# A change to a kernel

A Trainium2 kernel in raw Bass. Each change is traced through the code before it is run; then its result is given, and at the end why.

## The inputs

From the reference program:

~~~python
kernel_name = 'mk_seq_postln_d2_jaxref_r8_29ec37'
~~~

The reference program's inputs, by name, type and shape:

~~~text
L0_attn_resid_pre: float32 [8, 256, 128]
L0_attn_W_Q: float32 [16, 128, 64]
L0_attn_b_Q: float32 [16, 64]
L0_attn_W_K: float32 [16, 128, 64]
L0_attn_b_K: float32 [16, 64]
L0_attn_W_V: float32 [16, 128, 64]
L0_attn_b_V: float32 [16, 64]
L0_attn_W_O: float32 [16, 64, 128]
L0_attn_b_O: float32 [128]
L0_attn_ln1_w: float32 [128]
L0_attn_ln1_b: float32 [128]
L0_attn_ln2_w: float32 [128]
L0_attn_ln2_b: float32 [128]
L0_ffn_Wr: float32 [128, 16]
L0_ffn_br: float32 [16]
L0_ffn_W1: float32 [16, 128, 256]
L0_ffn_b1: float32 [16, 256]
L0_ffn_W2: float32 [16, 256, 128]
L0_ffn_b2: float32 [16, 128]
L1_attn_W1: float32 [1, 128]
L1_attn_b1: float32 [128]
L1_attn_W2: float32 [256, 128]
L1_ffn_wqkv: float32 [2, 128, 1536]
L1_ffn_q_scale: float32 [2, 64]
L1_ffn_k_scale: float32 [2, 64]
L1_ffn_wo: float32 [2, 512, 128]
L1_ffn_ln_g: float32 [2, 128]
L1_ffn_ln_b: float32 [2, 128]
L1_ffn_w1: float32 [2, 128, 682]
L1_ffn_b1: float32 [2, 682]
L1_ffn_w2: float32 [2, 341, 128]
L1_ffn_b2: float32 [2, 128]
~~~

## The kernel

This version passes the check below. Parts that the changes do not touch are left out, as marked.

~~~python
import concourse.bass as bass
from concourse import mybir
from contextlib import ExitStack
F32 = mybir.dt.float32
BF16 = mybir.dt.bfloat16
I32 = mybir.dt.int32
ALU = mybir.AluOpType
ACT = mybir.ActivationFunctionType
AX = mybir.AxisListType
P = 128
D = 128
B, S = 8, 256
TB = S // P
NT = B * TB
CH = 4
NC = NT // CH
EPS = 1e-5
H0, DH = 16, 64
PAIRS0 = H0 // 2
SLOTS = B * PAIRS0
# ... lines 21 to 26 stand in the diff
HID = 341
FCH = [(0, 128), (128, 128), (256, HID - 256)]
SCRATCH = 11264
NEG = -1e30
R_BQ, R_BK, R_BV, R_BO, R_LN1W, R_LN1B, R_CB1 = 0, 8, 16, 24, 25, 26, 27
R_B1, R_LV = 28, 60
LV = 8
FREE = 1
def build_program(nc, A, out):
    with ExitStack() as ctx:
        def sb(name, shape, dt=F32):
            return ctx.enter_context(nc.sbuf_tensor(name, shape, dt))
        def sem(name):
            return ctx.enter_context(nc.semaphore(name))
        psum = ctx.enter_context(nc.psum_tensor("psum", [P, 8, 512], F32))
        def bank(k):
            return psum[:, k, :]
        ident = sb("ident", [P, P])
        identb = sb("identb", [P, P], BF16)
        causal = sb("causal", [P, P])
        band0 = sb("band0", [P, 2, P], BF16)
        band1 = sb("band1", [P, 2, 192], BF16)
        shift = sb("shift", [P, P])
# ... lines 50 to 55 stand in the diff
        bo_all = sb("bo_all", [P, D])
        w_qkv0 = sb("w_qkv0", [P, PAIRS0, WCOLS])
        w_o0 = sb("w_o0", [P, PAIRS0, D])
        ln2w = sb("ln2w", [P, D])
        ln2b = sb("ln2b", [P, D])
        w_r = sb("w_r", [P, NE])
        br = sb("br", [P, NE])
        b2e = sb("b2e", [NE, D])
        w1c = sb("w1c", [P, D])
        w2c = sb("w2c", [P, 2, D])
        wqkv1 = sb("wqkv1", [P, 3 * INNER])
        wo1 = sb("wo1", [P, PAIRS1, D])
        wf1 = sb("wf1", [P, 2 * HID])
        wf2 = sb("wf2", [P, 3, D])
# ... lines 70 to 74 left out
        stream = sb("stream", [P, 3 * NT, D])
        x3 = stream[:, 0:NT, :]
        acc = stream[:, NT:2 * NT, :]
        x0 = stream[:, 2 * NT:3 * NT, :]
        x5 = x0
        big = sb("big", [P, SLOTS * S])
# ... lines 81 to 96 left out
        def from_big(*dims):
            return carve(0, dims)
        def from_scratch(*dims):
            return carve(1, dims)
        xT = sb("xT", [P, NT * P])
        comb = sb("comb", [P, NT, NE])
# ... lines 103 to 106 left out
        x_in = sem("x_in")
        w_in = sem("w_in")
        rows_zero = sem("rows_zero")
        rows_in = [sem(f"rows_in{i}") for i in range(2)]
        qkv_in, wo_in, bias_in = sem("qkv_in"), sem("wo_in"), sem("bias_in")
        const_ready = sem("const_ready")
        vec_ps = sem("vec_ps")
        vec_ready = sem("vec_ready")
        bo_ps = sem("bo_ps")
        phase_done = sem("phase_done")
# ... lines 117 to 123 left out
        a_var, a_rstd, a_xn, a_tr, a_xt = (sem(f"a_{n}") for n in ("var", "rstd", "xn", "tr", "xt"))
        xn = x3
        bv_wide = acc[:, 0:PAIRS0, :]
        bv_ready = sem("bv_ready")
        bo_ready = sem("bo_ready")
# ... lines 129 to 131 left out
        kZ = [from_scratch(2, S) for i in range(2)]
        vS = [from_scratch(TB, P) for i in range(2)]
        pr = [from_scratch(TB, 2, S) for i in range(2)]
        pt = [from_scratch(TB * S) for i in range(2)]
        mx = from_scratch(4)
# ... lines 137 to 142 stand in the diff
                                    "pt0", "pt1", "z", "zsb"))
        def score_bank(s, t):
            return bank(2 * s + t)
        def slot_live(g):
            return not isinstance(g, int) or 0 <= g < SLOTS
        def later(count):
            return not isinstance(count, int) or count > 0
        def run_slots(eng, slot):
            full = (2, SLOTS - 4)
            for g in range(-3, full[0]):
                slot(g, g % 2, g // 2)
            with eng.Fori(0, (full[1] - full[0]) // 2) as i:
                for s in range(2):
                    slot(i * 2 + (full[0] + s), s, i + full[0] // 2)
            for g in range(full[1], SLOTS):
                slot(g, g % 2, g // 2)
        at[1] = 0
        mid = [from_scratch(CH, D) for i in range(2)]
        uC = [from_scratch(CH, D) for i in range(2)]
        lg = from_scratch(NT, NE)
        ex = from_scratch(NT, NE)
        rmax = from_scratch(NT)
        rsum = from_scratch(NT)
        m8 = from_scratch(NT, 8)
        top2 = from_scratch(NT, 8)
# ... lines 168 to 183 stand in the diff
        x2 = [from_big(TB, D) for _ in range(4)]
        sqj = two(from_big, TB, D)
        ssq = two(from_big, TB)
        mq = two(from_big, TB)
        rn = two(from_big, TB)
        nrm = two(from_big, TB, D)
        xnT = [from_big(2 * S) for _ in range(4)]
        rel = two(from_big, TB * S)
        zb = two(from_big, S)
        az = two(from_big, S)
        sp = two(from_big, S)
        (e_var, e_rstd, e_x2, e_ssq, e_mq, e_rn, e_nrm, e_xnps, e_xn, e_sim, e_rel, e_ctr, e_zb, e_log, e_sp,
         e_o, e_y, e_yvar, e_yrstd, e_x3) = (sem(f"e_{n}") for n in (
# ... lines 197 to 204 left out
        v1 = two(from_big, TB, INNER)
        sq1 = two(from_big, INNER)
        t1 = two(from_big, INNER)
        t2 = two(from_big, INNER)
        qk = [two(from_big, 2 * INNER) for _ in range(2)]
        q1T = two(from_big, PAIRS1, S)
        k1Z = two(from_big, PAIRS1, 2, S)
# ... lines 212 to 231 left out
        (f_xc, f_xT, f_hT, f_qk, f_sq, f_rot, f_add, f_ss, f_rk, f_kn, f_rq, f_rq8, f_vps, f_v, f_tr, f_trs,
         f_s, f_nb, f_e, f_p, f_t, f_pt0, f_pt1, f_z, f_zsb, f_wo, f_xm, f_sh, f_var, f_rstd, f_hn,
         f_h2ps, f_h2, f_g, f_a, f_gl, f_hg, f_w2, f_x, f_zero, f_wqk, f_wv, f_wwo, f_wf1, f_wf2) = (
             sem(f"f_{n}") for n in (
# ... lines 236 to 238 left out
        layer_in = sem("layer_in")
        h_var, h_rstd, h_out = sem("h_var"), sem("h_rstd"), sem("h_out")
# ... lines 241 to 262 left out
        def run_steps(eng, step, after=None):
# ... lines 264 to 276 left out
        out_sem = sem("out_sem")
# ... lines 278 to 280 left out
        def _(sp_):
            sp_.dma_start(x0[:], A["L0_attn_resid_pre"].rearrange("b (t p) d -> p (b t) d", p=P)).then_inc(x_in, 16)
# ... lines 283 to 285 left out
            for r, name in ((R_BQ, "Q"), (R_BK, "K"), (R_BV, "V")):
                sp_.dma_start(vrows[0][r:r + PAIRS0, :], A[f"L0_attn_b_{name}"].rearrange("(a two) k -> a (two k)", two=2)
                              ).then_inc(rows_in[0], 16)
            for j, name in enumerate("QKV"):
                for h in range(2):
                    o = j * P + h * DH
                    sp_.dma_start(w_qkv0[:, :, o:o + DH],
                                  A[f"L0_attn_W_{name}"].rearrange("(a two) d k -> two d a k", two=2)[h]).then_inc(qkv_in, 16)
            sp_.dma_start(w_o0[:], A["L0_attn_W_O"].rearrange("h k d -> (h k) d").rearrange("(a p) d -> p a d", p=P)
                          ).then_inc(wo_in, 16)
            sp_.dma_start(bo_all[:], A["L0_attn_b_O"].partition_broadcast(P)).then_inc(bias_in, 16)
# ... lines 297 to 322 stand in the diff
            sp_.wait_ge(layer_in, 32)
            n_in = [32]
            def second(dst, src_):
                sp_.dma_start(dst, src_).then_inc(layer_in, 16)
                n_in[0] += 16
            for ready in (f_wqk, f_wv, f_wwo, f_wf1, f_wf2):
                sp_.sem_inc(ready, B)
# ... lines 330 to 333 left out
            sp_.sem_inc(f_wqk, B)
# ... lines 335 to 337 left out
            sp_.sem_inc(f_wv, B)
# ... lines 339 to 341 left out
            sp_.sem_inc(f_wwo, B)
            sp_.wait_ge(f_hg, B)
            second(lv[:], vec[:, R_LV + LV:R_LV + 2 * LV])
            layer1_load(second, 1, ("f1",))
            sp_.wait_ge(layer_in, n_in[0])
            sp_.sem_inc(f_wf1, B)
# ... lines 348 to 350 left out
            sp_.sem_inc(f_wf2, B)
# ... lines 352 to 357 left out
        def _(pool):
            pool.memset(mhalf[:], -0.5)
            pool.memset(onecol[:], 1.0)
            pool.memset(ident[:], 0.0)
# ... lines 362 to 367 left out
            pool.affine_select(out=ident[:], in_=ident[:], compare_op=ALU.not_equal, fill=1.0, base=0,
                               pattern=[[-1, P]], channel_multiplier=1)
            pool.affine_select(out=causal[:], in_=causal[:], compare_op=ALU.is_ge, fill=0.0, base=0,
                               pattern=[[-1, P]], channel_multiplier=1)
            pool.affine_select(out=band0[:], in_=band0[:], compare_op=ALU.is_ge, fill=NEG, base=0,
                               pattern=[[0, 2], [-1, P]], channel_multiplier=1)
            pool.affine_select(out=band1[:], in_=band1[:], compare_op=ALU.is_ge, fill=NEG, base=WIN,
                               pattern=[[0, 2], [-1, 192]], channel_multiplier=1)
            pool.affine_select(out=shift[:], in_=shift[:], compare_op=ALU.not_equal, fill=1.0, base=1,
                               pattern=[[-1, P]], channel_multiplier=1)
            pool.affine_select(out=carry[:], in_=carry[:], compare_op=ALU.not_equal, fill=1.0,
                               base=-(P - 1), pattern=[[-1, P]], channel_multiplier=1)
            pool.drain()
            pool.affine_select(out=band0[:], in_=band0[:], compare_op=ALU.is_ge, fill=NEG, base=WIN,
                               pattern=[[0, 2], [1, P]], channel_multiplier=-1)
# ... lines 383 to 388 stand in the diff
                pool.tensor_tensor(rstd[:, c, :], ve[:, c, :], mhalf[:, 0:CH], ALU.pow).then_inc(a_rstd, 1)
            end_phase(pool, 1)
            for s in range(2):
                pool.memset(kZ[s][64:P, 0, :], 0.0)
                pool.memset(kZ[s][0:64, 1, :], 0.0)
            pool.drain().then_inc(b_zero, 1)
            def rows(r, n, src, w=P):
                pool.dma_start(vrows[1][r:r + n, 0:w], src).then_inc(rows_in[1], 16)
            rows(R_B1, NE * KE, A["L0_ffn_b1"].rearrange("e (k p) -> (e k) p", p=P))
            for la in range(LAYERS):
                rows(R_LV + LV * la, 1, A["L1_ffn_ln_g"][la:la + 1, :])
                rows(R_LV + LV * la + 1, 1, A["L1_ffn_ln_b"][la:la + 1, :])
                for half in range(2):
                    for c, (o, w) in enumerate(FCH):
                        rows(R_LV + LV * la + 2 + 3 * half + c, 1,
                             A["L1_ffn_b1"][la:la + 1, half * HID + o:half * HID + o + w], w)
            def load(dst, src):
                pool.dma_start(dst, src).then_inc(w_in, 16)
            load(ln2w[:], A["L0_attn_ln2_w"].partition_broadcast(P))
            load(w_r[:], A["L0_ffn_Wr"])
            load(br[:], A["L0_ffn_br"].partition_broadcast(P))
            load(b2e[:], A["L0_ffn_b2"])
            load(w1c[:], A["L1_attn_W1"].rearrange("a d -> (a d)").partition_broadcast(P))
            load(w2c[:], A["L1_attn_W2"].rearrange("(a p) d -> p a d", p=P))
            load(tab[:], A["tables"].rearrange("j (t p) k -> p j t k", p=P))
            for j, name in enumerate(("q", "k")):
                load(qks[:, j], A[f"L1_ffn_{name}_scale"].rearrange("a b -> (a b)").partition_broadcast(P)
# ... lines 416 to 419 left out
            pool.tensor_tensor(x3, x0, bo_all[:].unsqueeze(1).to_broadcast([P, NT, D]), ALU.add)
            pool.drain()
            pool.tensor_tensor(x0, x0, ln2b[:].unsqueeze(1).to_broadcast([P, NT, D]), ALU.add)
            pool.drain().then_inc(c_x0, 1)
            end_phase(pool, 2)
            pool.memset(top2[:], -1.0)
# ... lines 426 to 429 left out
            for q in range(NC + 1):
                if q < NC:
                    pool.wait_ge(c_mid, q + 1)
                    pool.tensor_tensor(uC[q % 2], mid[q % 2], x0[:, q * CH:(q + 1) * CH, :], ALU.add).then_inc(c_u, 1)
                    pool.wait_ge(c_var, c_count(q, 0))
                    ln_rstd(q, 0)
# ... lines 436 to 445 stand in the diff
                pool.tensor_tensor(rstd[:, b % 2, 0:TB], ve[:, b % 2, 0:TB], mhalf[:, 0:TB], ALU.pow).then_inc(e_rstd, 1)
            def inverse_norm0(b):
                pool.wait_ge(e_mq, b + 1)
                pool.tensor_tensor(rn[b % 2][:], mq[b % 2][:], mhalf[:, 0:TB], ALU.pow).then_inc(e_rn, 1)
# ... lines 450 to 471 left out
            def copy_x(m):
# ... lines 473 to 476 left out
                pool.tensor_copy(xc[:], stream[:, bass.ds(m * TB, TB), :]).then_inc(f_xc, 1)
            def add_rot(m, s, i):
# ... lines 479 to 482 left out
                pool.tensor_tensor(qk[s][t][:, j * INNER:(j + 1) * INNER], t1[i % 2], t2[i % 2],
                                   ALU.add).then_inc(f_add, 1)
# ... lines 485 to 490 left out
            def scale_keys(m, s):
                pool.drain()
                for t in range(TB):
                    kk = qk[s][t][:, INNER:].rearrange("p (h k) -> p h k", h=H1)
                    last = pool.tensor_tensor(kk, kk, rqk[:, t, H1:].unsqueeze(2).to_broadcast([P, H1, DH]), ALU.mult)
                last.then_inc(f_kn, 1)
# ... lines 497 to 518 left out
        def _(act):
# ... lines 520 to 524 left out
            act.activation(bv_wide, vec[:, R_BV:R_BV + PAIRS0].unsqueeze(2).to_broadcast([P, PAIRS0, P]),
                           ACT.Copy).then_inc(bv_ready, 1)
# ... lines 527 to 531 left out
            act.wait_ge(b_zero, 2)
            def qk_out(g, s):
# ... lines 534 to 537 left out
                act.activation(kZ[s][0:64, 0, :], bank(6)[0:64, S:2 * S], ACT.Identity,
                               bias=wst[s][0:64, 3 * P + 1:3 * P + 2])
                act.activation(kZ[s][64:P, 1, :], bank(6)[64:P, S:2 * S], ACT.Identity,
                               bias=wst[s][64:P, 3 * P + 1:3 * P + 2]).then_inc(b_qksb, 1)
            def expo(g, s, t):
# ... lines 543 to 545 left out
                for h in range(2):
                    last = act.activation(pr[s][:, t, h, :], score_bank(s, t)[:, h * S:(h + 1) * S], ACT.Exp,
                                          bias=nb[s][:, 2 * t + h:2 * t + h + 1], scale=DH ** -0.5,
                                          accum_out=sm[s][:, 2 * t + h:2 * t + h + 1])
                last.then_inc(b_e, 1)
            def probs_out(g):
# ... lines 552 to 554 left out
                act.activation(pt[0][:], bank(4), ACT.Copy).then_inc(b_pt0, 1)
            def z_out(g):
                act.wait_ge(b_z, g + 1)
                apart(act)
                act.activation(zT[:, g, :], bank(4)[:, 0:S], ACT.Copy).then_inc(b_zsb, 1)
            def slot(g, s, h):
                if slot_live(g): probs_out(g)
                if slot_live(g + 1): expo(g + 1, 1 - s, 0)
                if slot_live(g + 1): expo(g + 1, 1 - s, 1)
                if slot_live(g): z_out(g)
                if slot_live(g + 3): qk_out(g + 3, 1 - s)
            run_slots(act, slot)
# ... lines 567 to 600 stand in the diff
                act.wait_ge(e_x2, b + 1)
                for t in range(TB):
                    last = act.activation(sqj[b % 2][:, t, :], x2[b % 4][:, t, :], ACT.Square,
                                          accum_out=ssq[b % 2][:, t:t + 1])
                last.then_inc(e_ssq, 1)
            def turned_out0(b):
# ... lines 607 to 609 left out
                act.activation(xnT[b % 4][:], bank(b % 2), ACT.Copy).then_inc(e_xn, 1)
# ... lines 611 to 613 left out
            def counter_out(b):
# ... lines 615 to 618 left out
                act.activation(z, bank(4 + b % 2)[:, 0:S], ACT.Identity, bias=vec[:, R_CB1:R_CB1 + 1])
# ... lines 620 to 624 left out
                act.activation(a, a, ACT.Ln, bias=onecol[:]).then_inc(e_log, 1)
# ... lines 626 to 633 left out
            def shift_in(m, s):
# ... lines 635 to 638 left out
                act.activation(hT[s][64:P, 1:S], bank(5)[64:P, 0:S - 1], ACT.Copy).then_inc(f_hT, 1)
# ... lines 640 to 644 left out
            def value_out(m, s, t):
# ... lines 646 to 648 left out
                act.activation(v1[s][:, t, :], bank(4 + t), ACT.Copy).then_inc(f_v, 1)
            def turned_out(m, s, u):
# ... lines 651 to 655 left out
                if u % 2:
                    act.activation(q1T[s][:, a:a + 2, :], src, ACT.Copy).then_inc(f_trs, 1)
                else:
                    act.activation(k1Z[s][0:64, a:a + 2, 0, :], src[0:64], ACT.Copy)
                    act.activation(k1Z[s][64:P, a:a + 2, 1, :], src[64:P], ACT.Copy).then_inc(f_trs, 1)
            def expo(m, s, a):
# ... lines 662 to 665 left out
                for t in range(TB):
                    for h in range(2):
# ... lines 668 to 671 left out
                        last = act.activation(o, src, ACT.Exp, bias=nb1[k][:, t, h:h + 1],
                                              scale=rq8[s][:, t, 2 * a + h:2 * a + h + 1],
                                              accum_out=sm1[k][:, t, h:h + 1])
                last.then_inc(f_e, 1)
            def probs_out(m, a):
                act.wait_ge(f_t, m * 4 + a + 1)
                act.activation(pt1[0][:], bank(2)[:, 0:3 * P], ACT.Copy).then_inc(f_pt0, 1)
            def z_out(m, s, a):
# ... lines 680 to 682 left out
                act.activation(oT1[s][:, a, :], bank(2)[:, 0:S], ACT.Copy).then_inc(f_zsb, 1)
            def normed_out(m):
                act.wait_ge(f_wf1, m + 1)
                act.wait_ge(f_h2ps, m + 1)
                act.activation(h2T[:], bank(6)[:, 0:S], ACT.Identity,
                               scale=lv[:, 0:1], bias=lv[:, 1:2]).then_inc(f_h2, 1)
            def gelus(m):
# ... lines 690 to 692 left out
                for c, (o, w) in enumerate(FCH):
                    last = act.activation(gl[0:w, c, :], hidden_bank(1, c), ACT.Gelu, bias=lv[0:w, 5 + c:6 + c])
                last.then_inc(f_gl, 1)
# ... lines 696 to 723 left out
        def _(pe):
            pe.wait_ge(const_ready, 1)
            pe.wait_ge(rows_in[0], 16 * N_ROWS[0])
            pe.transpose(bank(7)[:, 0:P], vrows[0][:], ident[:]).then_inc(vec_ps, 1)
# ... lines 728 to 739 left out
            pe.wait_ge(b_zero, 2)
            def project(g, s, turn):
                pe.wait_ge(staged[s], (turn + 1) * 32)
# ... lines 743 to 788 left out
            def attn_out0(c):
                if c >= 2:
                    pe.wait_ge(c_mid, c - 1)
                else:
                    pe.wait_ge((b_qksb, b_vsb)[c], SLOTS)
# ... lines 794 to 799 left out
                mm.then_inc(c_o, 1)
# ... lines 801 to 804 left out
            def turn_x1(c):
# ... lines 806 to 810 left out
                mm.then_inc(c_xtps, 1)
            pe.wait_ge(rows_in[1], 16 * N_ROWS[1])
            pe.transpose(bank(0)[:, 0:P], vrows[1][:], ident[:]).then_inc(vec_ps, 1)
# ... lines 814 to 816 left out
            def logits(c):
                pe.wait_ge(c_xt, c + 1)
                for t in range(c * CH, (c + 1) * CH):
                    mm = pe.matmul(bank(2)[:, t * NE:(t + 1) * NE], xT[:, t * P:(t + 1) * P], w_r[:],
# ... lines 821 to 827 left out
            def turn_comb(c):
                pe.wait_ge(c_comb, 1)
                if c:
                    pe.wait_ge(c_ct, c)
                for t in range(CH):
                    mm = pe.transpose(bank(6)[0:NE, t * P:(t + 1) * P], comb[:, c * CH + t, :], ident[:])
                mm.then_inc(c_ctps, 1)
            def bias_out(c):
                pe.wait_ge(c_ct, c + 1)
                if c:
                    pe.wait_ge(c_acc, c)
                for t in range(CH):
# ... lines 840 to 878 stand in the diff
                if b >= 2:
                    pe.wait_ge(e_xn, b - 1)
                for t in range(TB):
                    pe.transpose(bank(b % 2)[:, t * P:(t + 1) * P], x2[b % 4][:, t, :], ident[:])
                    mm = pe.transpose(bank(b % 2)[:, S + t * P:S + (t + 1) * P], nrm[b % 2][:, t, :], ident[:])
# ... lines 884 to 1074 left out
        def _(dve):
            def ln_stats(src, n, k, ready):
# ... lines 1077 to 1082 left out
                dve.tensor_scalar(ve[:, k, 0:n], mv[:, k, 0:n, 1], EPS, None, ALU.add).then_inc(ready, 1)
            def ln_apply(dst, src, n, k):
                for t in range(n):
                    last = dve.tensor_scalar(dst(t), src(t), mv[:, k, t, 0:1], rstd[:, k, t:t + 1],
                                             ALU.subtract, ALU.mult)
                return last
# ... lines 1089 to 1091 left out
            for c in range(NC + 1):
                if c < NC:
                    ln_stats(lambda t: x0[:, c * CH + t, :], CH, c, a_var)
                if c:
                    dve.wait_ge(a_rstd, c)
# ... lines 1097 to 1102 stand in the diff
            dve.wait_ge(bias_in, 32)
            dve.wait_ge(bo_ps, 1)
            dve.tensor_tensor(bo_all[:], bo_all[:], bank(5)[:, 0:D], ALU.add).then_inc(bo_ready, 1)
            mask = causal[:].unsqueeze(1).to_broadcast([P, 2, P])
            def neg_max(g, s):
                dve.wait_ge(b_s, g + 1)
                s0, s1 = (score_bank(s, t).rearrange("p (h n) -> p h n", h=2) for t in range(TB))
                dve.tensor_tensor(s0[:, :, 0:P], s0[:, :, 0:P], mask, ALU.mult)
                dve.tensor_tensor(s1[:, :, P:S], s1[:, :, P:S], mask, ALU.mult)
                dve.drain()
                dve.tensor_reduce(mx[:, 0:2], s0[:, :, 0:P], AX.X, ALU.max)
                dve.tensor_reduce(mx[:, 2:4], s1, AX.X, ALU.max)
                dve.drain()
                dve.tensor_scalar(nb[s][:, 0:2], mx[:, 0:2], -DH ** -0.5, 0.0, ALU.mult, ALU.min)
                dve.tensor_scalar(nb[s][:, 2:4], mx[:, 2:4], -DH ** -0.5, None, ALU.mult).then_inc(b_nb, 1)
            def normalise(g, s):
# ... lines 1119 to 1121 left out
                for t in range(TB):
                    for h in range(2):
                        last = dve.tensor_scalar(pr[s][:, t, h, :], pr[s][:, t, h, :], rs[:, 2 * t + h:2 * t + h + 1],
                                                 None, ALU.mult)
                last.then_inc(b_p, 1)
# ... lines 1127 to 1152 left out
            def mid_stats(c):
                dve.wait_ge(c_o, c + 1)
# ... lines 1155 to 1181 left out
            bc = lambda v: v.unsqueeze(2).to_broadcast([P, NT, NE])
            dve.wait_ge(c_top, 1)
            dve.wait_ge(c_lg, NC)
            dve.tensor_tensor(lg[:], bank(2)[:, 0:NT * NE].rearrange("p (t e) -> p t e", t=NT),
                              br[:].unsqueeze(1).to_broadcast([P, NT, NE]), ALU.add)
            dve.drain()
            dve.tensor_reduce(rmax[:], lg[:], AX.X, ALU.max)
            dve.drain()
            dve.tensor_tensor(lg[:], lg[:], bc(rmax[:]), ALU.subtract).then_inc(c_sub, 1)
            dve.wait_ge(c_exp, 1)
            dve.tensor_reduce(rsum[:], ex[:], AX.X, ALU.add)
            dve.drain()
            dve.reciprocal(rsum[:], rsum[:])
            dve.drain()
            dve.tensor_tensor(ex[:], ex[:], bc(rsum[:]), ALU.mult)
            dve.drain()
            for t in range(NT):
                dve.max(m8[:, t, :], ex[:, t, :])
            dve.drain()
            dve.tensor_copy(top2[:, :, 0:2], m8[:, :, 0:2])
            dve.tensor_tensor(rsum[:], m8[:, :, 0], m8[:, :, 1], ALU.add)
# ... lines 1203 to 1234 stand in the diff
            def normed(b):
                dve.wait_ge(e_rstd, b + 1)
                ln_apply(lambda t: x2[b % 4][:, t, :], lambda t: acc[:, b * TB + t, :], TB, b % 2).then_inc(e_x2, 1)
            def square_floor(b):
                dve.wait_ge(e_ssq, b + 1)
                dve.tensor_scalar(mq[b % 2][:], ssq[b % 2][:], 1e-12, None, ALU.max).then_inc(e_mq, 1)
            def unit_rows(b):
# ... lines 1242 to 1244 left out
                for t in range(TB):
                    last = dve.tensor_scalar(nrm[b % 2][:, t, :], x2[b % 4][:, t, :], rn[b % 2][:, t:t + 1], None, ALU.mult)
                last.then_inc(e_nrm, 1)
            def softplus(b):
# ... lines 1249 to 1251 left out
                dve.scalar_tensor_tensor(sp[b % 2][:], zb[b % 2][:], 0.0, az[b % 2][:], ALU.max, ALU.add).then_inc(e_sp, 1)
            def end_stats(b):
                y = x2[b % 4]
                dve.wait_ge(e_o, b + 1)
                dve.tensor_tensor(y[:], y[:], bank(6 + b % 2)[:, 0:S].rearrange("p (t d) -> p t d", t=TB), ALU.add)
# ... lines 1257 to 1272 left out
            dve.sem_inc(f_x, B)
            def rotate(m, i):
# ... lines 1275 to 1288 left out
                dve.tensor_tensor(o2[:, :, 32:64], src[:, :, 0:32], cb[:, :, 32:64], ALU.mult).then_inc(f_rot, 1)
# ... lines 1290 to 1293 left out
            def query_scales(m, s):
                dve.wait_ge(f_rq, m + 1)
                dve.tensor_scalar(rq8[s][:], rqk[:, :, 0:H1], 8.0, None, ALU.mult)
                dve.tensor_scalar(nrq8[s][:], rqk[:, :, 0:H1], -8.0, None, ALU.mult).then_inc(f_rq8, 1)
            def neg_max(m, s, a):
# ... lines 1299 to 1303 left out
                dve.tensor_tensor(nb1[k][:], mx1[k][:], nrq8[s][:, :, 2 * a:2 * a + 2], ALU.mult).then_inc(f_nb, 1)
            def normalise1(m, a):
# ... lines 1306 to 1309 left out
                for h in range(2):
                    dve.tensor_scalar(p0[k][:, h, :], p0[k][:, h, :], rs1[k][:, 0, h:h + 1], None, ALU.mult)
                    last = dve.tensor_scalar(p1[k][:, h, WIN:S], p1[k][:, h, WIN:S], rs1[k][:, 1, h:h + 1], None, ALU.mult)
                last.then_inc(f_p, 1)
# ... lines 1314 to 1316 left out
            def residual_mid(m, s):
                dve.wait_ge(f_wo, m + 1)
                dve.tensor_tensor(xm[s][:], stream[:, bass.ds(m * TB, TB), :],
                                  bank(6)[:, 0:S].rearrange("p (t d) -> p t d", t=TB), ALU.add).then_inc(f_xm, 1)
            def residual_out(m, s):
                dve.wait_ge(f_w2, m + 1)
                dve.tensor_tensor(stream[:, bass.ds(m * TB + NT, TB), :], xm[s][:],
                                  bank(7)[:, 0:S].rearrange("p (t d) -> p t d", t=TB), ALU.add).then_inc(f_x, 1)
# ... lines 1325 to 1331 left out
            def gate(m):
# ... lines 1333 to 1335 left out
                for c, (o, w) in enumerate(FCH):
                    last = dve.scalar_tensor_tensor(hg[0:w, c, :], hidden_bank(0, c), lv[0:w, 2 + c:3 + c],
                                                    gl[0:w, c, :], ALU.add, ALU.mult)
                last.then_inc(f_hg, 1)
# ... lines 1340 to 1380 left out
def rotary_tables():
# ... lines 1382 to 1386 left out
    base = ((half + np.float32(0.4 * DH)) / np.float32(1.4 * DH)).astype(np.float32)
# ... lines 1388 to 1394 left out
def kernel(**inputs):
# ... lines 1396 to 1399 left out
    arrays, A = {}, {}
    for name in _INS + ["tables"]:
        a = rotary_tables() if name == "tables" else np.ascontiguousarray(inputs[name])
        arrays[f"in_{name}"] = a
        A[name] = nc.dram_tensor(f"in_{name}", a.shape, mybir.dt.from_np(a.dtype), kind="ExternalInput").ap()
# ... lines 1405 to 1408 left out
~~~

## The check

Each version is built for the chip and then run in the instruction-level simulator with its race detector on. The run must end, and the outputs must be finite and agree with the reference within bounds. A version can fail by a data race, a semaphore race, a deadlock, NaN or inf, wrong values, a read of memory that it has not written, or a refusal by the build. The simulator fills memory that was never written with NaN and refuses most reads of bytes that still belong to an earlier tile.

## Change 1, to the kernel above

~~~diff
--- before.py
+++ after.py
@@ -21,6 +21,9 @@
 WCOLS = 3 * P + 2
 NE, HE = 16, 256
 KE = HE // P
+EROWS = NT * P
+TILES = 2 * NT + NE - 1
+WROW = HE + KE
 LAYERS, H1, WIN = 2, 8, 64
 INNER = H1 * DH
 PAIRS1 = H1 // 2
@@ -50,6 +53,11 @@
         carry = sb("carry", [P, P])
         mhalf = sb("mhalf", [P, TB * H1])
         onecol = sb("onecol", [P, 1])
+        lower = sb("lower", [P, P])
+        ones = sb("ones", [P, P])
+        ebase = sb("ebase", [P, NE])
+        within = sb("within", [P, NE, NT])
+        steps = sb("steps", [P, TILES])
         zrow = sb("zrow", [P, 1])
         vrows = [sb(f"vrows{i}", [P, P]) for i in range(2)]
         vec = sb("vec", [P, P])
@@ -137,6 +145,10 @@
         nb = [from_scratch(4) for i in range(2)]
         sm = [from_scratch(4) for i in range(2)]
         rs = from_scratch(4)
+        zfill = from_scratch(NE * EROWS * D // (SLOTS * P))
+        d_fill = sem("d_fill")
+        xd = nc.dram_tensor("routed_in", (NE * EROWS, D), F32, kind="Internal").ap()
+        xd_fill = xd.rearrange("(g p r) d -> p g (r d)", g=SLOTS, p=P)
         staged = [sem(f"b_staged{i}") for i in range(2)]
         (b_zero, b_qk, b_qksb, b_v, b_vsb, b_s, b_nb, b_e, b_p, b_t0, b_t1, b_pt0, b_pt1, b_z, b_zsb) = (
             sem(f"b_{n}") for n in ("zero", "qk", "qksb", "v", "vsb", "s", "nb", "e", "p", "t0", "t1",
@@ -168,16 +180,43 @@
         rest = from_scratch(NT, NE)
         combT = [from_scratch(CH * P)[0:NE] for i in range(2)]
         (c_x0, c_top, c_o, c_mid, c_u, c_var, c_rstd, c_x1, c_xtps, c_xt, c_lg, c_sub, c_exp, c_comb,
-         c_two, c_ctps, c_ct, c_yb, c_acc) = (sem(f"c_{n}") for n in (
+         c_ctps, c_ct, c_yb, c_acc) = (sem(f"c_{n}") for n in (
              "x0", "top", "o", "mid", "u", "var", "rstd", "x1", "xtps", "xt", "lg", "sub", "exp",
-             "comb", "two", "ctps", "ct", "yb", "acc"))
+             "comb", "ctps", "ct", "yb", "acc"))
         at[0] = 0
-        w1e = [sb(f"w1e{i}", [P, HE]) for i in range(2)]
-        w2e = [sb(f"w2e{i}", [P, KE, D]) for i in range(2)]
-        gE = [from_scratch(KE, CH * P) for i in range(2)]
-        b1x = [from_scratch(KE) for i in range(2)]
-        we_in = [sem(f"we_in{i}") for i in range(2)]
-        u_ready, g_ready, y_ready, acc_done = (sem(n) for n in ("u_ready", "g_ready", "y_ready", "acc_done"))
+        w1all = from_big(NE, WROW)
+        w2all = from_big(NE, KE, D)
+        got = [[from_big(D) for t in range(NT)] for k in range(2)]
+        sel = from_scratch(NT, NE)
+        hi = from_scratch(NT, NE)
+        incl = from_scratch(NE, NT)
+        pos = from_scratch(NT, NE)
+        slotf = from_scratch(2, NT)
+        wgt = from_scratch(2, NT)
+        ncnt = from_scratch(NE)
+        nlive = from_scratch(NE, NT)
+        nt_e = from_scratch(NE)
+        cum = from_scratch(NE)
+        past = from_scratch(TILES, NE)
+        tile_e = from_scratch(TILES)
+        tile_c = from_scratch(TILES)
+        tile_j = from_scratch(TILES)
+        sloti = sb("sloti", [P, 2, NT], I32)
+        tile_ei = sb("tile_ei", [1, TILES], I32)
+        tile_row = sb("tile_row", [1, TILES], I32)
+        xtile = [from_scratch(D) for i in range(4)]
+        xtT = [from_scratch(P) for i in range(2)]
+        w1s = [from_scratch(WROW) for i in range(2)]
+        gE = [from_scratch(KE, P) for i in range(2)]
+        otile = [from_scratch(D) for i in range(4)]
+        base = x0
+        od = nc.dram_tensor("routed_out", (NE * EROWS, D), F32, kind="Internal").ap()
+        x_tile = [sem(f"x_tile{i}") for i in range(4)]
+        o_tile = [sem(f"o_tile{i}") for i in range(4)]
+        (d_w, d_b1, d_sel, d_rank, d_pos, d_sent, d_map, d_tr, d_xT, d_up, d_g, d_down, d_out, d_base) = (
+            sem(f"d_{n}") for n in ("w", "b1", "sel", "rank", "pos", "sent", "map", "tr", "xT", "up", "g",
+                                    "down", "out", "base"))
+        got_in = [sem(f"got{c}") for c in range(NC)]
         at[0] = 0
         def two(make, *dims):
             return [make(*dims) for _ in range(2)]
@@ -297,26 +336,41 @@
             sp_.dma_start(ln2b[:], A["L0_attn_ln2_b"].partition_broadcast(P)).then_inc(bias_in, 16)
             sp_.wait_ge(phase_done, 4)
             sp_.wait_ge(qkv_in, 6 * 16)
+            sp_.wait_ge(b_zero, 2)
             def stage(b, a, g, s):
                 if later(g - 1):
                     sp_.wait_ge(b_v, g - 1)
                     sp_.wait_ge(b_qksb, g - 1)
                 sp_.dma_start(wst[s][:], w_qkv0[:, a, :]).then_inc(staged[s], 16)
                 sp_.dma_start(xst[s][:], xT[:, bass.ds(b * S, S)]).then_inc(staged[s], 16)
+                sp_.dma_start(xd_fill[:, bass.ds(g, 1), :].rearrange("p a n -> p (a n)"), zfill).then_inc(d_fill, 16)
             for a in range(PAIRS0):
                 stage(0, a, a, a % 2)
             with sp_.Fori(1, B) as b:
                 with sp_.Fori(0, PAIRS0 // 2) as pp:
                     for s in range(2):
                         stage(b, pp * 2 + s, b * PAIRS0 + pp * 2 + s, s)
-            for e in range(2):
-                sp_.dma_start(w1e[e][:], A["L0_ffn_W1"][e]).then_inc(we_in[e], 16)
-                sp_.dma_start(w2e[e][:], A["L0_ffn_W2"][e].rearrange("(k p) d -> p k d", p=P)).then_inc(we_in[e], 16)
-            with sp_.Fori(1, NE // 2) as i:
-                for e in range(2):
-                    sp_.wait_ge(y_ready, i * (2 * NC) + ((e - 1) * NC + 2))
-                    sp_.dma_start(w1e[e][:], A["L0_ffn_W1"][i * 2 + e]).then_inc(we_in[e], 16)
-                    sp_.dma_start(w2e[e][:], A["L0_ffn_W2"][i * 2 + e].rearrange("(k p) d -> p k d", p=P)).then_inc(we_in[e], 16)
+            sp_.wait_ge(c_o, NC)
+            sp_.dma_start(w1all[:, :, 0:HE], A["L0_ffn_W1"].rearrange("e d h -> d e h")).then_inc(d_w, 16)
+            for k in range(KE):
+                sp_.dma_start(w2all[:, :, k, :], A["L0_ffn_W2"].rearrange("e (k p) d -> k p e d", p=P)[k]
+                              ).then_inc(d_w, 16)
+            sp_.wait_ge(d_map, 1)
+            sp_.wait_ge(d_sent, 2 * NT * 16)
+            def fetch(j):
+                if j >= 4:
+                    sp_.wait_ge(d_tr, j - 3)
+                row = sp_.value_load(tile_row[0:1, j:j + 1], min_val=0, max_val=NE * EROWS - P)
+                sp_.dma_start(xtile[j % 4], xd[bass.ds(row, P), :]).then_inc(x_tile[j % 4], 16)
+            def put(j):
+                sp_.wait_ge(d_out, j + 1)
+                row = sp_.value_load(tile_row[0:1, j:j + 1], min_val=0, max_val=NE * EROWS - P)
+                sp_.dma_start(od[bass.ds(row, P), :], otile[j % 4]).then_inc(o_tile[j % 4], 16)
+            for j in range(TILES + 4):
+                if j < TILES:
+                    fetch(j)
+                if j >= 4:
+                    put(j - 4)
             sp_.wait_ge(phase_done, 16)
             sp_.dma_start(lv[:], vec[:, R_LV:R_LV + LV]).then_inc(layer_in, 16)
             sp_.dma_start(rotc[:], rot[:, 0]).then_inc(layer_in, 16)
@@ -383,6 +437,15 @@
             pool.affine_select(out=band1[:], in_=band1[:], compare_op=ALU.is_ge, fill=NEG, base=0,
                                pattern=[[0, 2], [1, 192]], channel_multiplier=-1)
             pool.tensor_copy(identb[:], ident[:])
+            pool.memset(lower[:], 1.0)
+            pool.memset(ones[:], 1.0)
+            pool.memset(within[:], 1.0)
+            pool.iota(ebase[:], [[EROWS, NE]], base=0, channel_multiplier=0, allow_small_or_imprecise_dtypes=True)
+            pool.iota(steps[:], [[1, TILES]], base=0, channel_multiplier=0, allow_small_or_imprecise_dtypes=True)
+            pool.drain()
+            pool.memset(within[:, :, 0], 0.0)
+            pool.affine_select(out=lower[:], in_=lower[:], compare_op=ALU.is_ge, fill=0.0, base=-1,
+                               pattern=[[1, P]], channel_multiplier=-1)
             pool.drain().then_inc(const_ready, 1)
             for c in range(NC):
                 pool.wait_ge(a_var, c + 1)
@@ -436,10 +499,19 @@
                 if q >= 1:
                     pool.wait_ge(c_var, c_count(q - 1, 1))
                     ln_rstd(q - 1, 1)
-            for c in range(NC):
-                y = acc[:, c * CH:(c + 1) * CH, :]
-                pool.wait_ge(c_xtps, c + 1)
-                pool.tensor_tensor(y, y, y, ALU.add).then_inc(c_two, 1)
+            pool.wait_ge(d_pos, 1)
+            pool.wait_ge(d_fill, SLOTS * 16)
+            for t in range(NT):
+                for k in range(2):
+                    pool.indirect_dma_start(out=xd, out_offset=bass.IndirectOffsetOnAxis(ap=sloti[:, k, t:t + 1], axis=0),
+                                            in_=acc[:, t, :], in_offset=None).then_inc(d_sent, 16)
+            for i in range(4):
+                pool.wait_ge(o_tile[i], 16 * len(range(i, TILES, 4)))
+            for t in range(NT):
+                for k in range(2):
+                    pool.indirect_dma_start(out=got[k][t], out_offset=None, in_=od,
+                                            in_offset=bass.IndirectOffsetOnAxis(ap=sloti[:, k, t:t + 1], axis=0)
+                                            ).then_inc(got_in[t // CH], 16)
             end_phase(pool, 3)
             def norm_rstd(b):
                 pool.wait_ge(e_var, b + 1)
@@ -567,34 +639,40 @@
             end_phase(act, 2)
             act.wait_ge(vec_ps, 2)
             act.activation(vec[:, R_B1:P], bank(0)[:, R_B1:P], ACT.Copy).then_inc(vec_ready, 1)
-            act.sem_inc(g_ready, 2)
+            act.drain()
+            act.wait_ge(c_o, NC)
+            act.activation(w1all[:, :, HE:WROW], vec[:, R_B1:R_B1 + NE * KE].rearrange("p (e k) -> p e k", k=KE),
+                           ACT.Copy).then_inc(d_b1, 1)
             for c in range(NC):
                 act.wait_ge(c_xtps, c + 1)
                 act.activation(xT[:, c * CH * P:(c + 1) * CH * P], bank(4 + c % 2), ACT.Copy).then_inc(c_xt, 1)
             act.wait_ge(c_sub, 1)
             act.activation(ex[:], lg[:], ACT.Exp).then_inc(c_exp, 1)
-            def gelu(n, u, e):
-                if u % NC == 0:
-                    act.activation(b1x[u // NC], vec[:, bass.ds(e * KE + R_B1, KE)], ACT.Copy)
-                    act.drain()
-                act.wait_ge(u_ready, n + 1)
-                act.wait_ge(y_ready, n + 1)
-                for kt in range(KE):
-                    last = act.activation(gE[u % 2][:, kt, :], bank(2 * (u % 2) + kt), ACT.Gelu,
-                                          bias=b1x[u // NC][:, kt:kt + 1])
-                last.then_inc(g_ready, 1)
             def comb_out(c):
                 act.wait_ge(c_ctps, c + 1)
                 if c >= 2:
                     act.wait_ge(c_yb, c - 1)
                 act.activation(combT[c % 2], bank(6)[0:NE, :], ACT.Copy).then_inc(c_ct, 1)
-            with act.Fori(0, NE // 2 - 1) as i:
-                for u in range(2 * NC):
-                    gelu(i * 2 * NC + u, u, i * 2 + u // NC)
-            for u in range(2 * NC):
-                gelu((NE // 2 - 1) * 2 * NC + u, u, NE - 2 + u // NC)
-                if u < NC:
-                    comb_out(u)
+            for c in range(NC):
+                comb_out(c)
+            def gelu(j):
+                act.wait_ge(d_up, j + 1)
+                if j >= 2:
+                    act.wait_ge(d_down, j - 1)
+                for kt in range(KE):
+                    last = act.activation(gE[j % 2][:, kt, :], bank(2 + j % 2)[:, kt * P:(kt + 1) * P], ACT.Gelu,
+                                          bias=w1s[j % 2][:, HE + kt:HE + kt + 1])
+                last.then_inc(d_g, 1)
+            def out_tile(j):
+                act.wait_ge(d_down, j + 1)
+                if j >= 4:
+                    act.wait_ge(o_tile[j % 4], 16 * (j // 4))
+                act.activation(otile[j % 4], bank(4 + j % 2)[:, 0:D], ACT.Copy).then_inc(d_out, 1)
+            for j in range(TILES + 1):
+                if j < TILES:
+                    gelu(j)
+                if j >= 1:
+                    out_tile(j - 1)
             end_phase(act, 3)
             act.preload_act_table_set("natural_log_exp_and_others")
             def squares(b):
@@ -840,39 +918,49 @@
                     mm = pe.matmul(bank(7)[:, t * P:(t + 1) * P], combT[c % 2][:, t * P:(t + 1) * P],
                                    b2e[:], start=True, stop=True)
                 mm.then_inc(c_yb, 1)
-            pe.sem_inc(y_ready, 2)
-            def up(n, u, turn):
-                if u % NC == 0:
-                    pe.wait_ge(we_in[u // NC % 2], (turn + 1) * 32)
-                pe.wait_ge(g_ready, n + 1)
+            pe.wait_ge(d_sel, 1)
+            flat = sel.rearrange("p t e -> p (t e)")
+            pe.matmul(bank(0)[:, 0:NT * NE], lower[:], flat, start=True, stop=True)
+            pe.matmul(bank(1)[:, 0:NT * NE].rearrange("p (e t) -> p e t", t=NT), ones[:],
+                      sel.rearrange("p t e -> p e t"), start=True, stop=True).then_inc(d_rank, 1)
+            for c in range(NC + 1):
+                if c < NC:
+                    turn_comb(c)
+                if c >= 1:
+                    bias_out(c - 1)
+            def turn_tile(j):
+                pe.wait_ge(x_tile[j % 4], 16 * (j // 4 + 1))
+                if j >= 2:
+                    pe.wait_ge(d_xT, j - 1)
+                pe.transpose(bank(j % 2)[:, 0:P], xtile[j % 4], ident[:]).then_inc(d_tr, 1)
+            def up(j):
+                pe.wait_ge(d_xT, j + 1)
+                if j >= 2:
+                    pe.wait_ge(d_g, j - 1)
                 for kt in range(KE):
-                    mm = pe.matmul(bank(2 * (u % 2) + kt), w1e[u // NC % 2][:, kt * P:(kt + 1) * P],
-                                   xT[:, (u % NC) * CH * P:(u % NC + 1) * CH * P], start=True, stop=True)
-                mm.then_inc(u_ready, 1)
-            def down(n, u):
-                pe.wait_ge(g_ready, n + 1 + 2)
-                pe.wait_ge(acc_done, n + 1)
-                for t in range(CH):
-                    for kt in range(KE):
-                        mm = pe.matmul(bank(4 + u % 2)[:, t * P:(t + 1) * P], gE[u % 2][:, kt, t * P:(t + 1) * P],
-                                       w2e[u // NC][:, kt, :], start=(kt == 0), stop=(kt == KE - 1))
-                mm.then_inc(y_ready, 1)
-            pe.wait_ge(vec_ready, 1)
-            up(0, 0, 0)
-            pe.wait_ge(c_comb, 1)
-            with pe.Fori(0, NE // 2 - 1) as i:
-                for u in range(2 * NC):
-                    up(i * 2 * NC + u + 1, u + 1, i + (u + 1) // (2 * NC))
-                    down(i * 2 * NC + u, u)
-            for u in range(2 * NC):
-                n = (NE // 2 - 1) * 2 * NC + u
-                if u + 1 < 2 * NC:
-                    up(n + 1, u + 1, NE // 2 - 1)
-                down(n, u)
-                if u < NC:
-                    turn_comb(u)
-                if 1 <= u <= NC:
-                    bias_out(u - 1)
+                    mm = pe.matmul(bank(2 + j % 2)[:, kt * P:(kt + 1) * P], w1s[j % 2][:, kt * P:(kt + 1) * P],
+                                   xtT[j % 2], start=True, stop=True)
+                mm.then_inc(d_up, 1)
+            def down(j):
+                e = pe.value_load(tile_ei[0:1, j:j + 1], min_val=0, max_val=NE - 1)
+                pe.wait_ge(d_g, j + 1)
+                if j >= 2:
+                    pe.wait_ge(d_out, j - 1)
+                for kt in range(KE):
+                    mm = pe.matmul(bank(4 + j % 2)[:, 0:D], gE[j % 2][:, kt, :], w2all[:, bass.ds(e, 1), kt, :],
+                                   start=(kt == 0), stop=(kt == KE - 1))
+                mm.then_inc(d_down, 1)
+            pe.wait_ge(d_map, 1)
+            pe.wait_ge(d_w, 3 * 16)
+            turn_tile(0)
+            turn_tile(1)
+            up(0)
+            for j in range(TILES):
+                if j + 2 < TILES:
+                    turn_tile(j + 2)
+                if j + 1 < TILES:
+                    up(j + 1)
+                down(j)
             end_phase(pe, 3)
             def turn0(b):
                 pe.wait_ge(e_nrm, b + 1)
@@ -1097,6 +1185,7 @@
                     ln_apply(lambda t: xn[:, (c - 1) * CH + t, :], lambda t: x0[:, (c - 1) * CH + t, :], CH,
                              c - 1).then_inc(a_xn, 1)
             end_phase(dve, 1)
+            dve.memset(zfill, 0.0)
             for s in range(2):
                 dve.memset(score_bank(s, 0).rearrange("p (h n) -> p h n", h=2)[:, :, P:S], 0.0)
             dve.drain().then_inc(b_zero, 1)
@@ -1203,32 +1292,100 @@
             dve.drain()
             dve.tensor_scalar(rsum[:], rsum[:], 1e-9, None, ALU.max)
             for t in range(NT):
-                dve.match_replace(rest[:, t, :], top2[:, t, :], ex[:, t, :], 0.0)
+                dve.match_replace(rest[:, t, :], top2[:, t, :], ex[:, t, :], -1.0)
             dve.drain()
             dve.reciprocal(rsum[:], rsum[:])
-            dve.tensor_tensor(rest[:], ex[:], rest[:], ALU.subtract)
-            dve.drain()
-            dve.tensor_tensor(comb[:], rest[:], bc(rsum[:]), ALU.mult).then_inc(c_comb, 1)
-            dve.sem_inc(acc_done, 2)
-            dve.wait_ge(c_two, NC)
-            def add_expert(n, u, e):
-                dve.wait_ge(y_ready, n + 1 + 2)
-                for t in range(CH):
-                    tt = (u % NC) * CH + t
-                    dve.scalar_tensor_tensor(acc[:, tt, :], bank(4 + u % 2)[:, t * P:(t + 1) * P],
-                                             comb[:, tt, e], acc[:, tt, :], ALU.mult, ALU.add)
-                dve.drain().then_inc(acc_done, 1)
-            with dve.Fori(0, NE // 2 - 1) as i:
-                for u in range(2 * NC):
-                    add_expert(i * 2 * NC + u, u, bass.ds(i * 2 + u // NC, 1))
-            for u in range(2 * NC):
-                e = NE - 2 + u // NC
-                add_expert((NE // 2 - 1) * 2 * NC + u, u, slice(e, e + 1))
-                if 1 <= u <= NC:
-                    y = acc[:, (u - 1) * CH:u * CH, :].rearrange("p t d -> p (t d)")
-                    dve.wait_ge(c_yb, u)
-                    dve.tensor_tensor(y, y, bank(7), ALU.add).then_inc(c_acc, 1)
-                    dve.drain()
+            dve.tensor_scalar(sel[:], rest[:], 0.0, None, ALU.is_lt)
+            dve.drain().then_inc(d_sel, 1)
+            dve.tensor_tensor(rest[:], ex[:], sel[:], ALU.mult)
+            dve.drain()
+            dve.tensor_tensor(comb[:], rest[:], bc(rsum[:]), ALU.mult)
+            dve.drain().then_inc(c_comb, 1)
+            dve.wait_ge(d_rank, 1)
+            total = bank(1)[:, 0:NT * NE].rearrange("p (e t) -> p e t", t=NT)
+            dve.tensor_tensor_scan(incl.rearrange("p e t -> p (e t)"), within[:].rearrange("p e t -> p (e t)"),
+                                   bank(1)[:, 0:NT * NE], 0.0, ALU.mult, ALU.add)
+            dve.drain()
+            dve.tensor_copy(ncnt, incl[:, :, NT - 1])
+            dve.tensor_tensor(pos, incl.rearrange("p e t -> p t e"), total.rearrange("p e t -> p t e"), ALU.subtract)
+            dve.drain()
+            dve.tensor_tensor(pos, pos, bank(0)[:, 0:NT * NE].rearrange("p (t e) -> p t e", e=NE), ALU.add)
+            dve.drain()
+            dve.tensor_tensor(pos, pos, ebase[:].unsqueeze(1).to_broadcast([P, NT, NE]), ALU.add)
+            dve.drain()
+            dve.tensor_tensor(pos, pos, sel, ALU.mult)
+            dve.drain()
+            dve.tensor_reduce(slotf[:, 0, :], pos, AX.X, ALU.max)
+            dve.tensor_reduce(slotf[:, 1, :], pos, AX.X, ALU.add)
+            dve.drain()
+            dve.tensor_tensor(slotf[:, 1, :], slotf[:, 1, :], slotf[:, 0, :], ALU.subtract)
+            dve.drain()
+            dve.tensor_copy(sloti[:], slotf)
+            dve.drain().then_inc(d_pos, 1)
+            n1 = ncnt[0:1, :]
+            dve.tensor_scalar(nlive[0:1], ebase[0:1, :].rearrange("p (a t) -> p a t", a=1).to_broadcast([1, NE, NT]),
+                              float(P) / EROWS, None, ALU.mult)
+            dve.drain()
+            dve.tensor_tensor(nlive[0:1], n1.unsqueeze(2).to_broadcast([1, NE, NT]), nlive[0:1], ALU.is_gt)
+            dve.drain()
+            dve.tensor_reduce(nt_e[0:1, :], nlive[0:1], AX.X, ALU.add)
+            dve.drain()
+            dve.tensor_tensor_scan(cum[0:1, :], ones[0:1, 0:NE], nt_e[0:1, :], 0.0, ALU.mult, ALU.add)
+            dve.drain()
+            dve.tensor_scalar(tile_j[0:1, :], cum[0:1, NE - 1:NE].to_broadcast([1, TILES]), -1.0, None, ALU.add)
+            dve.drain()
+            dve.tensor_tensor(tile_j[0:1, :], tile_j[0:1, :], steps[0:1, :], ALU.min)
+            dve.drain()
+            c1 = cum[0:1, :].unsqueeze(1).to_broadcast([1, TILES, NE])
+            dve.tensor_tensor(past[0:1], c1, tile_j[0:1, :].unsqueeze(2).to_broadcast([1, TILES, NE]), ALU.is_le)
+            dve.drain()
+            dve.tensor_reduce(tile_e[0:1, :], past[0:1], AX.X, ALU.add)
+            dve.drain()
+            dve.tensor_tensor(past[0:1], past[0:1], c1, ALU.mult)
+            dve.drain()
+            dve.tensor_reduce(tile_c[0:1, :], past[0:1], AX.X, ALU.max)
+            dve.drain()
+            dve.tensor_tensor(tile_c[0:1, :], tile_j[0:1, :], tile_c[0:1, :], ALU.subtract)
+            dve.drain()
+            dve.scalar_tensor_tensor(tile_c[0:1, :], tile_e[0:1, :], float(NT), tile_c[0:1, :], ALU.mult, ALU.add)
+            dve.drain()
+            dve.tensor_scalar(tile_c[0:1, :], tile_c[0:1, :], float(P), None, ALU.mult)
+            dve.tensor_copy(tile_ei[:], tile_e[0:1, :])
+            dve.drain()
+            dve.tensor_copy(tile_row[:], tile_c[0:1, :])
+            dve.drain().then_inc(d_map, 1)
+            dve.tensor_tensor(hi, pos, slotf[:, 0, :].unsqueeze(2).to_broadcast([P, NT, NE]), ALU.is_equal)
+            dve.drain()
+            dve.tensor_tensor(hi, hi, comb[:], ALU.mult)
+            dve.drain()
+            dve.tensor_reduce(wgt[:, 0, :], hi, AX.X, ALU.add)
+            dve.drain()
+            dve.tensor_tensor(hi, comb[:], hi, ALU.subtract)
+            dve.drain()
+            dve.tensor_reduce(wgt[:, 1, :], hi, AX.X, ALU.add)
+            for c in range(NC):
+                dve.wait_ge(c_yb, c + 1)
+                dve.scalar_tensor_tensor(base[:, c * CH:(c + 1) * CH, :].rearrange("p t d -> p (t d)"),
+                                         acc[:, c * CH:(c + 1) * CH, :].rearrange("p t d -> p (t d)"), 2.0, bank(7),
+                                         ALU.mult, ALU.add).then_inc(c_acc, 1)
+            dve.wait_ge(d_b1, 1)
+            dve.wait_ge(d_w, 3 * 16)
+            def take_tile(j):
+                e = dve.value_load(tile_ei[0:1, j:j + 1], min_val=0, max_val=NE - 1)
+                if j >= 2:
+                    dve.wait_ge(d_g, j - 1)
+                dve.tensor_copy(w1s[j % 2], w1all[:, bass.ds(e, 1), :].rearrange("p a n -> p (a n)"))
+                dve.wait_ge(d_tr, j + 1)
+                if j >= 2:
+                    dve.wait_ge(d_up, j - 1)
+                dve.tensor_copy(xtT[j % 2], bank(j % 2)[:, 0:P]).then_inc(d_xT, 1)
+            for j in range(TILES):
+                take_tile(j)
+            for t in range(NT):
+                dve.wait_ge(got_in[t // CH], CH * 2 * 16)
+                dve.scalar_tensor_tensor(acc[:, t, :], got[0][t], wgt[:, 0, t:t + 1], base[:, t, :], ALU.mult, ALU.add)
+                dve.drain()
+                dve.scalar_tensor_tensor(acc[:, t, :], got[1][t], wgt[:, 1, t:t + 1], acc[:, t, :], ALU.mult, ALU.add)
             end_phase(dve, 3)
             def norm_stats(b):
                 ln_stats(lambda t: acc[:, b * TB + t, :], TB, b % 2, e_var)
~~~

### Trace

1. The diff, hunk by hunk.
 - Constants: EROWS = 2048, TILES = 47, WROW = 258.
 - SBUF: `lower`, `ones`, `ebase`, `within`, `steps`.
 - Phase 2: `zfill` (512 words), `d_fill`, DRAM `xd`.
 - Phase 3: big holds `w1all`, `w2all`, `got`; scratch holds the routing tables, `xtile`, `xtT`, `w1s`, `gE`, `otile`; `base = x0`; DRAM `od`; the `d_*`, `x_tile`, `o_tile`, `got_in` semaphores.
 - SP: 64 fill DMAs, weight loads, `fetch` and `put`.
 - Pool: constants, 32 scatters, 32 gathers.
 - ACT: b1 into `w1all`, combT, gelu, `out_tile` (banks 2 to 6).
 - PE: rank matmuls (banks 0, 1), comb and bias (6, 7), tile pipeline (0 to 5).
 - DVE: `zfill`, selection, ranks, map, weights, `take_tile`, final sum.

2. Space. Big: 16*258 + 16*2*128 + 2*16*128 = 4128 + 4096 + 4096 = 12320 words, under SLOTS*S = 16384. Phase 3 scratch: the old part ends with combT at 4128; tables 2285 reach 6413; xtile 512, xtT 256, w1s 516, gE 512, otile 512 reach 8721, under 11264 if `SCRATCH` counts words. Plain SBUF shrinks, since w1e and w2e took 1024 words and the new tensors take about 700.

3. Reuse of big. Can `w1all` overwrite attention outputs still being read? SP and ACT both do `wait_ge(c_o, NC)`, and `c_o` is incremented by the last matmul of each output chunk, so the PE reads are over. ACT writes columns 256:258 and the DMA writes 0:256, which are disjoint. DVE waits `d_b1` and 48 on `d_w`, the total of three DMAs.

4. Selection. `match_replace(..., -1.0)` marks the two top probabilities, and `is_lt 0` gives sel in {0,1}. The padding of top2 is -1.0, which no exponential equals. `lower` keeps 1 where -1 - p + j >= 0, so p < j; the matmul gives an exclusive rank inside a tile. The scan resets at t = 0 through `within[:, :, 0] = 0`, and incl - total is the exclusive count over earlier tiles. With ebase = 2048e all values are exact. The larger selected expert has e >= 1, so slotf[0] >= 2048 and unselected zeros never match it; the smaller may be slot 0, which sum - max yields. Each PSUM-reading DVE op has a single PSUM input.

5. Map. nlive compares n with 128t, so nt_e = ceil(n/128). The cumulative sum's last entry is the live tile count L. `tile_j = min(steps, cum[NE-1] - 1)`. tile_e counts cum <= j, tile_c is j minus the previous cum, row = (16e + c)*128. For L = 40: j = 0 gives expert 0 row 0, j = 39 the last live tile, and j = 40..46 all give tile 39 again.

6. Fill. SP waits `b_zero` 2, so DVE's memset of zfill precedes the reads. Does all of xd get zeros before the scatter? Pool waits `d_fill` at 64*16 = 1024, the full total. Is zfill overwritten earlier by phase 3 tables? Without the omitted lines 129-131, its offset would be 1024+512+2048+1024+4+8+8+4 = 4632, over hi, incl and pos; DVE writes those with no wait on `d_fill`. If those lines carve wst, xst and a query buffer (772+512+512), it is 6428, past tile_j's end at 6413, where xtile and xtT follow `d_sent` and hence `d_fill`. The deciding lines are left out; this remains open.

7. Scatter. Slots are unique over (token, expert), so the 32 scatters touch disjoint rows. SP waits `d_sent` 512 before the first fetch. Rows beyond n_e inside a live tile were zeroed, so no NaN reaches the matmuls.

8. Tile pipeline. j = 0: fetch; transpose to bank 0; DVE copies, d_xT 1; up into bank 2; gelu; down into bank 4; out_tile. j = 2: turn waits d_xT 1, xtT waits d_up 1, w1s waits d_g 1, up waits d_g 1, gelu waits d_down 1, down waits d_out 1. Each is a reader of the same parity slot. j = 46 is the same with 45. Cycle check: SP issues fetches 0..4 before put(0); down(0) needs only turns 0..2; fetch(5) needs d_tr 2. out_tile(4) waits o_tile[0] 16 from put(0). No cycle.

9. Comb section. PE gives `d_rank` before turn_comb; DVE computes d_map before waiting c_yb, and PE waits d_map only after the bias loop. bias_out(1) waits c_acc 1, which DVE gives after c_yb 1. This closes. Banks 0 and 1 are reused by turn_tile only after `d_map`, later than DVE's reads of both.

10. Semaphores. x_tile[i] gets its next increment only after d_tr, past PE's wait. o_tile[i] is waited by ACT before otile[i] is rewritten, hence before the next put on it. got_in[c] is waited at 4*2*16 = 128, its total. No partial count of mixed DMAs is waited on.

11. Writes to od. Do two puts touch the same rows with nothing between? `put(j)` waits `d_out, j+1` and issues `od[bass.ds(row, P), :]`. With L = 40, put(39) writes tile 39's rows and increments o_tile[3]; put(40) writes the same rows and increments o_tile[0]. Before put(40), SP waits only d_out 41 and, in fetch(44), d_tr 41. d_out 41 comes from out_tile(40), which waits o_tile[0] at 160, the completion of put(36), and not put(39). So put(39) and put(40) may be in flight together. The Trainium skill (DMA page) says two DMAs on one queue are not ordered and only a completion semaphore orders them. Repetition is avoided only for L = 47; 4096 assignments over 16 experts give 47 only if the remainders fall in an extreme pattern, with L nearer 40 for an even routing.

12. Harm of that overlap. Both puts carry the same result, so the values stay right; Pool's gathers wait for all o_tile totals. It is still a write-write pair on DRAM that nothing orders, which a race detector using real row addresses and unordered DMA completion would report. A detector that treats one SP queue as ordered would not.

13. Remaining operands. `w2all[:, bass.ds(e, 1), kt, :]` has shape [P,1,128] against [P,128]; element counts agree, and whether the builder demands equal rank is not shown. Many `value_load` calls need registers, also not shown. The final sum writes acc only after got_in, later than the scatters' reads and base's read.

14. Weighing. The arithmetic, the pipeline and the counts hold. The firmest fault is the unordered repeated put of the last live tile into `od`; the zfill lifetime is a second possible race. Rank and register questions come after. The forecast is a data race, with real doubt because the overlapping puts write equal data from one queue.

Verdict before the run: it fails with a data race (chance of passing: 45 in 100).

### Result

The version failed with a data race.

~~~text
RaceCondition: Single-core race (core 0)
WRITE(routed_out) without proper synchronization with prior op WRITE(routed_out) that updates o_tile2 to 160, but this WRITE only waited on o_tile2 >= 144. Both are SDMA packets (numbered per (queue, engine) ring, over the whole run, in the order their producers registered them): prior is packets on HWDGE queue of SP (qSPDynamicHW) engines 0,1,2,3,4,5,6,7,8,9,10,11,12,13,14,15 (#289 on engine 0); current is packets on HWDGE queue of SP (qSPDynamicHW) engines 0,1,2,3,4,5,6,7,8,9,10,11,12,13,14,15 (#291 on engine 0): same ring (engine 0), but no packet from #289 up to (not including) #291 carrie [cut]
Prior Instruction I-1401 :  SP DMACopy out=[dt.float32@routed_out_set:R[SP_tmp_1399][[128, 128], [1, 128]], R64[SP_bcreg1_lo:SP_bcreg1_hi]] in=[dt.float32@scratch_set+8465:[[11264, 128], [1, 128]], R64[SP_bcreg1_lo:SP_bcreg1_hi]] queue=qSPDynamicHW mode=Copy oob_is_err=True cce_op=AluOpType.bypass single_packet=False ant_dge_precooked=True  update:S[o_tile2]+=16
Current Instruction I-1431 :  SP DMACopy out=[dt.float32@routed_out_set:R[SP_tmp_1429][[128, 128], [1, 128]], R64[SP_bcreg1_lo:SP_bcreg1_hi]] in=[dt.float32@scratch_set+8593:[[11264, 128], [1, 128]], R64[SP_bcreg1_lo:SP_bcreg1_hi]] queue=qSPDynamicHW mode=Copy oob_is_err=True cce_op=AluOpType.bypass single_packet=False ant_dge_precooked=True  update:S[o_tile3]+=16
~~~

## Trying a fix

Step 11 found it. The message's o_tile2 at 160 belongs to put(38) and its o_tile3 write to put(39). The 144 counted is put(34), through out_tile(38). The rows repeat one tile earlier than the step's example; the ring text is cut. Each repeated put needs its predecessor's completion.

~~~diff
--- before.py
+++ after.py
@@ -365,4 +365,6 @@
             def put(j):
                 sp_.wait_ge(d_out, j + 1)
+                if j >= 2 * NT:
+                    sp_.wait_ge(o_tile[(j - 1) % 4], 16 * ((j - 1) // 4 + 1))
                 row = sp_.value_load(tile_row[0:1, j:j + 1], min_val=0, max_val=NE * EROWS - P)
                 sp_.dma_start(od[bass.ds(row, P), :], otile[j % 4]).then_inc(o_tile[j % 4], 16)
~~~

There are 4096 assignments, so at least 32 live tiles, and only put(32) onward can repeat rows. Each such put now waits for the whole preceding put, which chains all writes to the last live tile. For put(39) the count is 160 on o_tile[2]. The awaited put is already issued and depends on nothing later, so no cycle arises. The remaining risk is a hidden fault in the final gathers and sum or in left-out lines. Chance of passing: 85 in 100.

The patched version passed the check.

The pass confirms that the added wait removes the reported race and brings no deadlock; the patched version was not run on a chip. It cures the fault, since each put that can repeat rows waits for the one before. It gives up the overlap of consecutive puts from `put(32)` on, although with 39 live tiles only those from `put(39)` on repeat rows.

## Why change 1 failed

The rule is on the Trainium skill's DMA page: a shared queue or engine does not order two DMAs, only a completion semaphore does. Before the change no DMA wrote expert results: DVE summed them into `acc`, paced by `y_ready`. By the code the repeated puts carry the same bytes and the gathers wait for every `o_tile` total, so either landing order leaves the same data. Only the checker objects; a chip was not run.

The trace in hindsight. The forecast was right, and for the reported cause. Step 11 decided it, and its reasoning holds with 39 live tiles in place of the example's 40. Step 2's end of 8721 is confirmed: the message puts `otile[2]` at 8465, so `otile` starts at 8209 and ends 512 words later. Step 12's doubt is settled: the checker does not treat the shared SP ring as ordering these two writes. Step 6 rested on left-out lines: the patched version passed with `zfill` untouched, so the check finds no race there, though the printed lines do not show its offset. Step 13's rank and register doubts are settled, since the same lines built and ran.

To carry over. When a fixed-length loop pads with repeats of a clamped index, check that the repeated iterations' DMA writes either go to disjoint rows or are ordered, for instance by a wait for the previous write's completion semaphore, even on one queue.
